# A change to a kernel

A Trainium2 kernel in raw Bass for eight cores. Each change is traced through the code before it is run; then its result is given, and at the end why.

## The inputs

From the reference program:

~~~python
kernel_name = 'mk_prb_d1_jaxref_2048_968005'
def setup_inputs(seed: int = 0):
    np.random.seed(seed)
    _w = jnp.asarray
    def _L0_attn_setup():
        import jax, jax.numpy as jnp
        import numpy as np
        HIDDEN = 2048
        INTER = 4096
        KCONV = 4096
        DT_RANK = 128
        SSM_N = 16
        B_SZ, SEQ = (2, 4096)
        key = jax.random.key(seed)
        ks = jax.random.split(key, 8)
        s = 0.02
        return {'hidden_states': jax.random.normal(ks[0], (B_SZ, SEQ, HIDDEN), jnp.float32), 'W_in': jax.random.normal(ks[1], (2 * INTER, HIDDEN), jnp.float32) * s, 'conv_w': jax.random.normal(ks[2], (INTER, KCONV), jnp.float32) * s, 'W_x': jax.random.normal(ks[3], (DT_RANK + 2 * SSM_N, INTER), jnp.float32) * s, 'W_dt': jax.random.normal(ks[4], (INTER, DT_RANK), jnp.float32) * s, 'b_dt': jax.random.normal(ks[5], (INTER,), jnp.float32) * s, 'D': jnp.ones((INTER,), jnp.float32), 'W_out': jax.random.normal(ks[6], (HIDDEN, INTER), jnp.float32) * s}
    _L0_attn_in = _L0_attn_setup()
    def _L0_ffn_setup():
        import jax, jax.numpy as jnp
        import numpy as np
        B, P = (32, 256)
        DIMS = [2048, 4096, 4096, 2048]
        key = jax.random.key(seed)
        ks = jax.random.split(key, 7)
        def lin(k, fan_out, fan_in):
            s = 1.0 / np.sqrt(fan_in)
            return jax.random.uniform(k, (fan_out, fan_in), jnp.float32, -s, s)
        return {'classifier_input': jax.random.normal(ks[0], (B, P, DIMS[0]), jnp.float32), 'W1': lin(ks[1], DIMS[1], DIMS[0]), 'b1': jax.random.uniform(ks[2], (DIMS[1],), jnp.float32, -0.02, 0.02), 'W2': lin(ks[3], DIMS[2], DIMS[1]), 'b2': jax.random.uniform(ks[4], (DIMS[2],), jnp.float32, -0.02, 0.02), 'W3': lin(ks[5], DIMS[3], DIMS[2]), 'b3': jax.random.uniform(ks[6], (DIMS[3],), jnp.float32, -0.02, 0.02)}
    _L0_ffn_in = _L0_ffn_setup()
    _d = {
        "L0_attn_hidden_states": _L0_attn_in["hidden_states"],
        "L0_attn_W_in": _L0_attn_in["W_in"],
        "L0_attn_conv_w": _L0_attn_in["conv_w"],
        "L0_attn_W_x": _L0_attn_in["W_x"],
        "L0_attn_W_dt": _L0_attn_in["W_dt"],
        "L0_attn_b_dt": _L0_attn_in["b_dt"],
        "L0_attn_D": _L0_attn_in["D"],
        "L0_attn_W_out": _L0_attn_in["W_out"],
        "L0_ffn_W1": _L0_ffn_in["W1"],
        "L0_ffn_b1": _L0_ffn_in["b1"],
        "L0_ffn_W2": _L0_ffn_in["W2"],
        "L0_ffn_b2": _L0_ffn_in["b2"],
        "L0_ffn_W3": _L0_ffn_in["W3"],
        "L0_ffn_b3": _L0_ffn_in["b3"],
    }
    _x0 = _d["L0_attn_hidden_states"]
    _d["L0_attn_hidden_states"] = jax.random.normal(jax.random.fold_in(jax.random.key(seed), 1), (1, 8192, 2048), dtype=_x0.dtype)
    del _x0
    return _d
~~~

## The kernel

This version passes the check below. Parts that the changes do not touch are left out, as marked.

~~~python
import numpy as np
import ml_dtypes
from contextlib import ExitStack
import concourse.bass as bass
import concourse.mybir as mybir
from concourse.bass_utils import run_bass_kernel_spmd
F32 = mybir.dt.float32
F16 = mybir.dt.float16
BF16 = mybir.dt.bfloat16
AF = mybir.ActivationFunctionType
ALU = mybir.AluOpType
HID = 2048
INTER = 4096
SEQ = 8192
N_CORES = 8
TC = SEQ // N_CORES
NT = TC // 128
TH = 512
NPAIR = 16
WNAME = ["WX", "WZ", "W1", "WC", "W2", "WO", "W3"]
KTILES = [8, 8, 8, 16, 16, 16, 16]
PAIRS = [16, 16, 16, 16, 16, 8, 8]
BASE = [0, 16, 32, 48, 64, 80, 88]
KIND = ["copy", "silu", "relu", "gate", "relu", "out", "out"]
DST = ["X1S", "ZS", "H1S", "GS", "H2S"]
SRC = {3: "X1S", 4: "H1S", 5: "GS", 6: "H2S"}
NG = sum(PAIRS)
L = NG - 1
G16 = BASE[3]
GO = BASE[5]
BLK = {"11": 0, "22": 1, "12": 2, "21": 3}
XSUM = {1: ("11", "22", ALU.add), 3: ("12", "22", ALU.subtract), 4: ("21", "11", ALU.subtract),
        6: ("12", "11", ALU.add), 7: ("21", "22", ALU.add)}
WSUM = {5: (0, 1, ALU.add), 2: (2, 3, ALU.add), 1: (0, 3, ALU.add),
        6: (2, 0, ALU.subtract), 7: (1, 3, ALU.subtract)}
LAND = {"22": 5, "11": 2, "12": 6, "21": 7}
SLOT = {3: {5: 4, 2: 5, 1: 0, 6: 6, 7: 3, 3: 1, 4: 2}}
for _s in (4, 5, 6):
    _c = SLOT[_s - 1]
    SLOT[_s] = {5: _c[5], 2: _c[2], 1: _c[1], 6: _c[3], 7: _c[4], 3: _c[6], 4: _c[7]}
TR_ORDER = [(j, q) for j in range(NT) for q in ((0, 1) if j < 4 else (1, 0))]
TR_NO = {jq: i + 1 for i, jq in enumerate(TR_ORDER)}
TR_BANK = {(0, 0): 0, (0, 1): 1, (1, 0): 2, (1, 1): 3, (2, 0): 4, (2, 1): 5, (3, 0): 6, (3, 1): 7,
# ... lines 44 to 51 stand in the diff
    return sum(g >= b for b in BASE) - 1
def raw_base(g):
    return (g % 6) * 4096
def raw_sem(g):
    return 2 * (g % 6)
def raw_val(g):
    return 16 * (g // 6 + 1)
def done(g):
    return g - 1
Q0, Q1, QL = 2, G16 // 2 - 1, NG // 2 - 1
QFIRST = [b // 2 for b in BASE[3:]]
INNER = (5, 2, 1)
DEEP = (5, 2, 1)
A_OF = {1: ("A", 0), 2: ("A", 1), 3: ("S", 3), 4: ("A", 3), 5: ("S", 0), 6: ("S", 1), 7: ("S", 2)}
B_OF = {1: ("B", 0, 0), 2: ("B", 1, 0), 3: ("B", 1, 1), 4: ("T", 3), 5: ("T", 0), 6: ("T", 1), 7: ("T", 2)}
IN_ORDER = {1: 1, 3: 2, 2: 3, 4: 4}
HOME = {5: (0, 3), 2: (1, 4), 1: (2, 5)}
SCRATCH = {5: 6, 1: 6, 2: 7}
def nested(m, q):
    if q <= Q1:
        return q >= Q0
    since = q - max(f for f in QFIRST if f <= q)
# ... lines 74 to 90 left out
WSLOT = {}
for _q in range(G16 // 2, QL + 1):
# ... lines 93 to 95 left out
    else:
        if _q == G16 // 2 + 1:
            _new = dict(zip([(_a, 0), (_a, 1), (_b, 0), (_b, 1)], range(8, 12)))
        else:
            _new = {(_a, 0): WSLOT[(_b - 4, 2)], (_a, 1): WSLOT[(_a - 4, 0)],
                    (_b, 0): WSLOT[(_b - 4, 0)], (_b, 1): WSLOT[(_b - 4, 1)]}
        _new.update({(_a, 2): WSLOT[(_a - 2, 3)], (_a, 3): WSLOT[(_b - 2, 3)],
                     (_b, 2): WSLOT[(_a - 2, 2)], (_b, 3): WSLOT[(_a - 2, 1)]})
    WSLOT.update(_new)
WLOAD = {}
_n = [G16 // 6] * 12
for _q in range(G16 // 2, QL + 1):
    for _i in (0, 1, 2, 3):
        for _g in (2 * _q, 2 * _q + 1):
            _n[WSLOT[(_g, _i)]] += 1
            WLOAD[(_g, _i)] = _n[WSLOT[(_g, _i)]]
# ... lines 112 to 122 left out
UNO = {u: n for n, u in enumerate(USES)}
def first(n):
    q, m, i = USES[n]
    return q - max(f for f in QFIRST if f <= q) == (1 if m == 1 else 2)
# ... lines 127 to 133 left out
def first_use(m, i, q):
    return UNO[(max(f for f in QFIRST if f <= q) + (1 if m == 1 else 2), m, i)]
# ... lines 136 to 156 left out
def build_program():
    nc = bass.Bass("TRN2", target_bir_lowering=False)
    dram = {}
    def din(name, shape, dt):
        dram[name] = nc.dram_tensor(name, shape, dt, kind="ExternalInput")
    din("X", [TC, HID], F32)
    din("XT", [HID, TC], F32)
    for w, nk, np_ in zip(WNAME, KTILES, PAIRS):
        din(w, [128, np_ * 4 * nk * 128], F16)
    din("CONST", [128, 113], F32)
    din("IDH", [128, 128], BF16)
    dram["OUT"] = nc.dram_tensor("OUT", [HID, TC], F32, kind="ExternalOutput")
    dram["TS"] = nc.dram_tensor("TS", [128, 9 * 2048], BF16, kind="Internal")
    for name in DST:
        dram[name] = nc.dram_tensor(name, [128, 4 * 16 * TH], BF16, kind="Internal")
    with ExitStack() as ctx:
        def sb(name, cols, dt):
            return ctx.enter_context(nc.sbuf_tensor(name, [128, cols], dt))
        def sem(name):
            return ctx.enter_context(nc.semaphore(name))
        sF = sb("sF", 7 * 8192, BF16)
        sW = sb("sW", 9 * 4096, F16)
        sM = sb("sM", 5120, F32)
        sST = sb("sST", NT * 32, F32)
        sCN = sb("sCN", 113, F32)
        sID = sb("sID", 128, BF16)
        sP5 = sb("sP5", 512, F32)
        ps = [ctx.enter_context(nc.psum_tensor(f"ps{b}", [128, 512], F32)) for b in range(8)]
        s_const, s_ident = sem("const"), sem("ident")
        s_x = [sem(f"x{j}") for j in range(NT)]
        s_wr = [sem(f"wr{i}") for i in range(12)]
        s_q = [sem(f"q{i}") for i in range(4)]
        s_ts = [sem(f"ts{i}") for i in range(4)]
        s_blk = {b: sem(f"blk{b}") for b in BLK}
        s_next = {b: sem(f"next{b}") for b in BLK}
        s_z = [sem(f"z{i}") for i in range(3)]
        s_st = [sem(f"st{i}") for i in range(3)]
        s_xcopy = sem("xcopy")
        s_res = [sem(f"res{u}") for u in range(2)]
        s_ring = [sem(f"ring{i}") for i in range(8)]
        s_end = [sem(f"end{u}") for u in range(2)]
        s_tr, s_std = sem("tr"), sem("std")
        s_m = {m: sem(f"m{m}") for m in (5, 2, 1, 3, 4, 6, 7)}
        s_ia = {m: sem(f"ia{m}") for m in INNER}
        s_ib = {m: sem(f"ib{m}") for m in INNER}
        s_ic = {m: sem(f"ic{m}") for m in INNER}
        s_id = {m: sem(f"id{m}") for m in INNER}
        s_bn, s_mean, s_neg = sem("bn"), sem("mean"), sem("neg")
        s_normd, s_evd = sem("normd"), sem("evd")
        s_w = {m: sem(f"w{m}") for m in (5, 2, 1, 6, 7)}
        s_ws = {m: sem(f"ws{m}") for m in INNER}
        s_xt = {m: sem(f"xt{m}") for m in INNER}
        s_i12 = {m: sem(f"i12_{m}") for m in INNER}
        s_i22 = {m: sem(f"i22_{m}") for m in INNER}
        s_f = {m: sem(f"f{m}") for m in (1, 3, 4, 6, 7)}
        s_d, s_e, s_c22, s_c11 = sem("d"), sem("e"), sem("c22"), sem("c11")
        s_gate = {b: sem(f"gate{b}") for b in BLK}
        s_resadd = sem("resadd")
        s_ln, s_rstd, s_nmr = sem("ln"), sem("rstd"), sem("nmr")
        s_norma, s_eva, s_open = sem("norma"), sem("eva"), sem("open")
        s_s2 = sem("s2")
        s_i11 = {m: sem(f"i11_{m}") for m in INNER}
        s_i21 = {m: sem(f"i21_{m}") for m in INNER}
        s_out = {b: sem(f"out{b}") for b in BLK}
# ... lines 221 to 235 left out
        def xt(j):
            if j < 6:
                return f_f32(4 + j // 2, j % 2)
            return sW[:, (j - 2) * 4096:(j - 1) * 4096].bitcast(F32)
        def xtm(j):
            return sM[:, (j % 4) * 1024:(j % 4 + 1) * 1024].bitcast(BF16)
        def stat(j, a, b):
            return sST[:, j * 32 + a:j * 32 + b]
# ... lines 244 to 254 left out
        def blk(g, i):
            c0 = WSLOT[(g, i)] * 2048
# ... lines 257 to 281 left out
        def ts_at(m, i):
            c0 = (INNER.index(m) * 3 + i - 2) * 2048
            return dram["TS"][:, c0:c0 + 2048]
# ... lines 285 to 304 left out
        def act_rows(name, p):
            return dram[name][:, :].rearrange("p (b k t) -> p b k t", b=4, k=16)[:, :, p, :]
        def out_at(g, b):
            r0 = (int(b[0]) - 1) * 1024 + (g - BASE[layer(g)]) * 128
            c0 = (int(b[1]) - 1) * 512
            return dram["OUT"][r0:r0 + 128, c0:c0 + 512]
        def whole(e, m, g):
            if nested(m, g // 2):
                e.wait_ge((s_ic, s_id)[g % 2][m], nth(m, g // 2))
            else:
                e.wait_ge(s_m[m], plain(m, g))
        def landed(e, s, b):
            if s == 3:
                e.wait_ge(s_blk[b], 16)
            else:
                e.wait_ge(s_next[b], 16 * (s - 3))
        def buffer_free(e, k):
            q, m, i = USES[k]
            e.wait_ge({2: s_ib, 3: s_ic, 4: s_id}[i][m], nth(m, q))
            if stored(k):
                e.wait_ge(s_ts[k % 4], 16 * store_count(k))
            made = [XNO[(q, m, j)] for j in (3, 4) if i == 2 and (q, m, j) in XNO]
            if made:
# ... lines 328 to 333 stand in the diff
                c0 = ((g - BASE[layer(g)]) * 4 + 2 * a) * n
                e.dma_start(sW[:, raw_base(g) + 2 * a * n:raw_base(g) + (2 * a + 2) * n],
                            dram[WNAME[layer(g)]][:, c0:c0 + 2 * n]).then_inc(s_wr[raw_sem(g) + a], 16)
            for j in range(4):
                load_x(j)
            load_w(0, 0)
            load_w(0, 1)
            load_x(4)
            load_x(5)
            load_w(1, 0)
            load_w(1, 1)
            load_x(6)
            load_x(7)
            for g in (2, 3):
                load_w(g, 0)
                load_w(g, 1)
            e.wait_ge(s_norma, NORM_A[6])
            load_w(4, 0)
            load_w(4, 1)
            e.wait_ge(s_normd, NORM_D[(7, 0)])
            load_w(5, 0)
            load_w(5, 1)
# ... lines 356 to 363 left out
            def load_block(g, i):
                c0 = ((g - BASE[layer(g)]) * 4 + i) * 2048
                e.dma_start(blk(g, i), dram[WNAME[layer(g)]][:, c0:c0 + 2048]).then_inc(s_wr[WSLOT[(g, i)]], 16)
            def load_next(s, b):
                o = BLK[b] * 8192
                e.dma_start(block(s, b), dram[SRC[s]][:, o:o + 8192]).then_inc(s_next[b], 16)
# ... lines 370 to 384 left out
            for i0, gs in ((0, (2 * q, 2 * q + 1)), (2, (2 * q, 2 * q + 1)), (0, (2 * q + 2, 2 * q + 3))):
                for g in gs:
                    for i in (i0, i0 + 1):
                        e.wait_ge(s_m[7], done(G16 - 6 + WSLOT[(g, i)] // 2))
                        load_block(g, i)
            for q in range(G16 // 2, QL + 1):
                g0, g1, N, M = 2 * q, 2 * q + 1, q + 1, q + 2
                x1 = nested(1, q)
                xn = N <= QL and nested(5, N)
# ... lines 394 to 397 left out
                if x1 and first(UNO[(q, 1, 2)]):
                    for i in (2, 3, 4):
                        store_sum(UNO[(q, 1, i)])
                if N in QFIRST:
# ... lines 402 to 407 left out
                if x1:
# ... lines 409 to 412 left out
                if N in QFIRST:
                    e.wait_ge(s_m[3], done(g1))
                    load_next(layer(g0) + 1, "12")
                if x1:
                    refill(UNO[(q, 1, 3)])
                if xn and first(UNO[(N, 5, 2)]):
# ... lines 419 to 423 left out
                if N in QFIRST:
                    e.wait_ge(s_m[4], done(g1))
                    load_next(layer(g0) + 1, "21")
                if x1:
                    refill(UNO[(q, 1, 4)])
                new = xn and first(UNO[(N, 5, 2)])
# ... lines 430 to 432 left out
                if new:
                    store_sum(UNO[(N, 2, 2)])
                if xn:
# ... lines 436 to 441 left out
                if xn:
                    if new:
# ... lines 444 to 448 left out
                if xn:
                    if new:
                        store_sum(UNO[(N, 2, 3)])
                    refill(UNO[(N, 5, 4)])
                if M in QFIRST:
# ... lines 454 to 461 left out
                if xn:
                    refill(UNO[(N, 2, 3)])
                    if new:
# ... lines 465 to 475 left out
        def pool_program(e):
# ... lines 477 to 482 left out
            def load_blk(s, b):
                o = BLK[b] * 8192
                e.dma_start(block(s, b), dram[SRC[s]][:, o:o + 8192]).then_inc(s_blk[b], 16)
# ... lines 486 to 488 left out
            x1 = dram["X1S"][:, :].rearrange("p (b k t) -> p b k t", b=4, k=16)
            for s, last, sel in ((2, (1, "21"), slice(0, 4, 3)), (0, (1, "22"), slice(1, 3))):
                e.wait_ge(s_open, STD_NO[last])
                for g in range(2):
                    e.dma_start(x1[:, sel, g, :],
                                stg(s).rearrange("p (b g t) -> p b g t", b=2, g=2)[:, :, g, :]).then_inc(s_st[s], 16)
            for p in range(2, GO):
                if p == G16 - 2:
                    whole(e, 5, G16 - 1)
                    whole(e, 2, G16 - 1)
                    load_blk(3, "12")
                    whole(e, 1, G16 - 1)
                    load_blk(3, "21")
                kind = KIND[layer(p)]
                if kind == "gate":
                    e.wait_ge(s_gate["11"], p - G16 + 1)
                    e.wait_ge(s_gate["22"], p - G16 + 1)
                elif kind == "copy":
                    e.wait_ge(s_c11, done(p))
                    e.wait_ge(s_out["21"], done(p))
                else:
                    e.wait_ge(s_out["11"], p - 15 if p < G16 else p - 31)
# ... lines 511 to 518 stand in the diff
                if G16 <= p + 2 < G16 + NPAIR:
                    if p + 2 == G16:
                        stored(2 * NPAIR - 1)
                    e.wait_ge(s_st[(p - 1) % 3], st_val(p - 1))
                    load_z(p + 2)
            def add(g, b):
                t = tile_no(g, b)
                if b in ("12", "21"):
                    e.wait_ge(s_out[b], done(g) - NPAIR)
                else:
                    e.wait_ge({"22": s_c22, "11": s_c11}[b], done(g))
                if g >= BASE[6]:
                    e.wait_ge(s_ring[t], ring_val(g - PAIRS[5]))
                e.dma_start(out_at(g, b), tile(g, b), accum_op=ALU.add).then_inc(s_ring[t], 16)
            e.wait_ge(s_xcopy, 16 * NT)
            for q in range(GO // 2, QL + 1):
# ... lines 535 to 540 stand in the diff
                if q + 1 in QFIRST or q == QL:
                    if g1 < L:
                        add(g1, "22")
                    add(g0, "11")
                else:
                    add(g0, "11")
                    add(g1, "22")
                if g1 < L:
                    add(g1, "11")
            for g in (L - 1, L):
                for b in ("12", "21", "22", "11"):
                    e.wait_ge(s_ring[tile_no(g, b)], ring_val(g if g < L or b in ("12", "21") else g - 2))
        def tensor_program(e):
            def transposes(j):
                for q in ((0, 1) if j < 4 else (1, 0)):
                    if j in NORM_A:
                        e.wait_ge(s_norma, NORM_A[j])
                    else:
                        e.wait_ge(s_normd, NORM_D[(j, q)])
                    b = TR_BANK[(j, q)]
                    for old in TR_ORDER[:TR_NO[(j, q)] - 1]:
                        if TR_BANK[old] == b and j >= 4 and old[0] >= j - 2:
                            if old in EVD:
# ... lines 564 to 571 left out
            def std(g, blk):
# ... lines 573 to 577 left out
                e.wait_ge(s_wr[raw_sem(g) + i], raw_val(g))
# ... lines 579 to 588 left out
            def product(g, m, bank):
# ... lines 590 to 593 left out
                if m in (3, 4) and s >= 3:
                    i = {3: 0, 4: 3}[m]
                    e.wait_ge(s_wr[WSLOT[(g, i)]], 16 * WLOAD[(g, i)])
                elif m in (3, 4):
                    e.wait_ge(s_wr[raw_sem(g) + m - 3], raw_val(g))
# ... lines 599 to 748 left out
            for q in range(G16 // 2, QL + 1):
                g0, g1, N = 2 * q, 2 * q + 1, q + 1
                last = N in QFIRST or N > QL
# ... lines 752 to 777 left out
                    inner_a(N, 5)
                    product_6(g1)
                    inner_b(N, 5)
                    product_7(g1)
                    inner_a(N, 2)
                    inner_c(N, 5)
                    inner_b(N, 2)
                    product_3(2 * N)
                    inner_d(N, 5)
                    inner_c(N, 2)
                    product_3(2 * N + 1)
                    inner_d(N, 2)
                    product_4(2 * N)
                else:
                    product_5(2 * N)
                    product_6(g1)
                    product_7(g1)
                    product_2(2 * N)
                    product_5(2 * N + 1)
                    product_3(2 * N)
                    product_2(2 * N + 1)
                    product_3(2 * N + 1)
                    product_4(2 * N)
        def vector_program(e):
# ... lines 802 to 807 stand in the diff
            def negmean(j):
                e.wait_ge(s_mean, j + 1)
                e.tensor_scalar(stat(j, 29, 30), stat(j, 24, 25), -1.0, None, ALU.mult).then_inc(s_neg, 1)
            def norm(j, lo, n):
                e.wait_ge(s_rstd, j + 1)
                if j >= 4:
                    e.wait_ge(s_tr, TR_NO[(j - 4, 1)])
                e.tensor_scalar(xtm(j)[:, lo:lo + n], xt(j)[:, lo:lo + n], stat(j, 24, 25), stat(j, 27, 28),
                                ALU.subtract, ALU.mult).then_inc(s_normd, 1)
            def evac(j, q):
                e.wait_ge(s_tr, TR_NO[(j, q)])
                dst = XN[f"{q + 1}{j // 4 + 1}"].rearrange("p (k t) -> p k t", k=8)
                src = ps[TR_BANK[(j, q)]][:].bitcast(BF16).rearrange("p (k t) -> p k t", k=8)
                e.tensor_copy(dst[:, :, (j % 4) * 128:(j % 4 + 1) * 128], src).then_inc(s_evd, 1)
            def strip(m, t):
                a, b, op = XSUM[m]
                o, x, y = (v.rearrange("p (k t) -> p k t", k=8)[:, :, t * 128:(t + 1) * 128]
                           for v in (FORM0[m], XN[a], XN[b]))
                e.tensor_tensor(o, x, y, op).then_inc(s_f[m], 1)
            def pieces(s, m, n):
                a, b, op = XSUM[m]
                o, x, y = (form(s, m), XN[a], XN[b]) if s == 0 else (form(s, m), block(s, a), block(s, b))
                w = (4096 if s == 0 else 8192) // n
# ... lines 831 to 833 left out
            def w_sum(g, m):
                a, b, op = WSUM[m]
                if m in (5, 2, 1):
                    e.wait_ge(s_wr[raw_sem(g) + (0 if m == 5 else 1)], raw_val(g))
# ... lines 838 to 845 left out
            def w_loaded(g, i):
                e.wait_ge(s_wr[WSLOT[(g, i)]], 16 * WLOAD[(g, i)])
# ... lines 848 to 851 left out
            def sum_2(g):
                w_loaded(g, 2)
                w_loaded(g, 3)
                e.tensor_tensor(blk(g, 2), blk(g, 2), blk(g, 3), ALU.add).then_inc(s_w[2], 1)
# ... lines 856 to 869 left out
            def sum_7(g):
                used(5, g // 2)
                e.wait_ge(s_w[1], done(g))
                e.tensor_tensor(blk(g, 1), blk(g, 1), blk(g, 0), ALU.subtract).then_inc(s_w[7], 1)
# ... lines 874 to 885 left out
            def inner_sum(q, m, i):
                a11, a12, a21, a22 = (w_quarter(q, m, k) for k in range(4))
                s1, s2, s3, s4 = (w_inner(q, m, j) for j in (5, 6, 7, 3))
                n = nth(m, q)
                k, mm = SUM_USES[SUM_USES.index((q, m)) - 1]
                e.wait_ge({1: s_ia, 2: s_ib, 3: s_ic, 4: s_ic}[i][mm], nth(mm, k))
                e.wait_ge(s_ws[mm], 4 * nth(mm, k))
                e.wait_ge(s_w[m], done(2 * q + 1))
                if i in (2, 4):
                    e.wait_ge(s_ws[m], 4 * n - 4 + i - 1 - (i == 4))
                out, a, b, op = {1: (s1, a21, a22, ALU.add), 2: (s2, s1, a11, ALU.subtract),
                                 3: (s3, a11, a21, ALU.subtract), 4: (s4, a12, s2, ALU.subtract)}[i]
                e.tensor_tensor(out, a, b, op).then_inc(s_ws[m], 1)
            def token_sum(q, m, i):
                s = layer(2 * q)
                b11, b12, b21, b22 = (x_quarter(q, m, k // 2, k % 2) for k in range(4))
                if i == 1:
                    e.wait_ge(s_m[m], plain(m, 2 * q - 1))
                    for k in {5: (1, 3, 7), 2: (1, 4, 6), 1: (1,)}[m]:
                        e.wait_ge(s_f[k], fbase(k, s) + 4)
                    e.tensor_tensor(b12, b12, b11, ALU.subtract).then_inc(s_xt[m], 1)
                    return
                n = UNO[(q, m, i)]
                if not first(n) and not kept(n):
                    return
                if n >= 4:
                    buffer_free(e, n - 4)
                else:
                    for k in (2, 1):
                        e.wait_ge(s_id[k], nth(k, Q1))
                        e.wait_ge(s_ws[k], 4 * nth(k, Q1))
                if i == 2:
                    e.wait_ge(s_xt[m], XNO[USES[first_use(m, 2, q)][:2] + (1,)])
                elif (q, m, 2) in XNO:
                    e.wait_ge(s_xt[m], XNO[(q, m, 2)])
                else:
                    k = UNO[(q, m, 2)]
                    e.wait_ge(s_q[k % 4], 16 * load_count(k))
                out, t2 = x_inner_sum(q, m, i), x_inner_sum(q, m, 2)
                a, b = {2: (b22, b12), 3: (t2, b11), 4: (b21, t2)}[i]
                e.tensor_tensor(out, a, b, ALU.subtract).then_inc(s_xt[m], 1)
# ... lines 927 to 935 left out
            def inner_12(q, m):
                e.wait_ge(s_ib[m], nth(m, q))
                e.wait_ge(s_i11[m], 2 * nth(m, q))
                e.wait_ge({5: s_c22, 2: s_c11, 1: s_e}[m], done(2 * q - 2))
                e.tensor_tensor(ps[HOME[m][0]][:, 256:512], ps[SCRATCH[m]][:, 0:256], p5_buf(m),
                                ALU.add).then_inc(s_i12[m], 1)
            def inner_22(q, m):
                e.wait_ge(s_ic[m], nth(m, q))
                e.wait_ge({5: s_c22, 2: s_c11, 1: s_e}[m], done(2 * q - 1))
                e.tensor_tensor(ps[HOME[m][1]][:, 256:512], ps[SCRATCH[m]][:, 0:256], p5_buf(m),
                                ALU.add).then_inc(s_i22[m], 1)
# ... lines 947 to 955 left out
            def gate(g, b, src):
# ... lines 957 to 959 left out
                e.scalar_tensor_tensor(dst, src, sCN[:, dcol:dcol + 1], dst, ALU.mult, ALU.mult).then_inc(s_gate[b], 1)
# ... lines 961 to 971 left out
            def b3_at(g, b):
                col = 97 + (int(b[0]) - 1) * 8 + g - BASE[6]
                return sCN[:, col:col + 1]
# ... lines 975 to 990 left out
            def close6(g):
                kind = KIND[layer(g)]
                src = ps[banks(g)[0]][:]
                e.wait_ge(s_m[6], done(g))
                e.wait_ge(s_e, done(g))
                if kind == "out":
                    close_out(g, "22", src)
                    return
                if kind == "copy":
                    if g != 4:
                        e.wait_ge(s_st[g % 3], st_val(g - 3))
                    out = stg(g % 3, BLK["22"])
                else:
                    out = fbuf(g % 2)
                    gate_done(g - 2, "22")
                e.tensor_tensor(out, src, e_buf(g % 2), ALU.add).then_inc(s_c22, 1)
                if kind == "gate":
                    e.wait_ge(s_c22, done(g))
                    gate(g, "22", fbuf(g % 2))
            def close7(g):
                kind = KIND[layer(g)]
                src = ps[banks(g)[1]][:]
                e.wait_ge(s_m[7], done(g))
                if kind == "out":
                    close_out(g, "11", src)
                    return
                out = stg(g % 3, BLK["11"]) if kind == "copy" else e_buf(g % 2)
                e.tensor_tensor(out, src, e_buf(g % 2), ALU.add).then_inc(s_c11, 1)
                if kind == "gate":
                    e.wait_ge(s_c11, done(g))
                    gate(g, "11", e_buf(g % 2))
            def gate_12(g):
                if KIND[layer(g)] == "gate":
                    e.wait_ge(s_m[3], done(g))
                    e.wait_ge(s_z[g % 3], 16 * ((g - G16) // 3 + 1))
                    gate(g, "12", ps[banks(g)[0]][:])
            def gate_21(g):
                if KIND[layer(g)] == "gate":
                    e.wait_ge(s_m[4], done(g))
                    gate(g, "21", ps[banks(g)[1]][:])
            def blocks(s, *bs):
# ... lines 1032 to 1048 stand in the diff
            negmean(4)
            stats(5)
            negmean(5)
            stats(6)
            negmean(6)
            evac(4, 0)
            stats(7)
            evac(5, 0)
            norm(7, 1024, 1024)
            norm(7, 0, 1024)
            evac(7, 1)
            evac(7, 0)
            for t in range(4):
                if t == 0:
                    e.wait_ge(s_eva, EVA[(4, 1)])
                    e.wait_ge(s_evd, EVD[(3, 0)])
                if t == 1:
                    e.wait_ge(s_eva, EVA[(5, 1)])
                if t == 2:
                    e.wait_ge(s_eva, EVA[(6, 1)])
                if t == 3:
                    e.wait_ge(s_evd, EVD[(7, 1)])
                strip(1, t)
            w_sum(2, 5)
            w_sum(2, 2)
            w_sum(2, 1)
            for t in range(4):
                if t == 2:
                    e.wait_ge(s_eva, EVA[(6, 0)])
                if t == 3:
                    e.wait_ge(s_evd, EVD[(7, 0)])
                strip(3, t)
# ... lines 1081 to 1087 stand in the diff
            x_inner_sums(1)
            make_d(2)
            w_sum(3, 1)
            make_e(2)
            w_sum(2, 6)
            w_sum(2, 7)
            e.wait_ge(s_std, STD_NO[(1, "22")])
            e.wait_ge(s_f[3], 4)
            pieces(0, 6, 2)
            make_d(3)
            make_e(3)
            e.wait_ge(s_f[4], 2)
            pieces(0, 7, 2)
            w_sum(4, 5)
            w_sum(5, 5)
            w_inner_sums(2, 5)
            close6(2)
            w_sum(3, 6)
            w_sum(4, 2)
            w_sum(5, 2)
            close7(2)
            w_inner_sums(2, 2)
            inner_12(2, 5)
# ... lines 1111 to 1113 left out
            close6(3)
            inner_22(2, 5)
            inner_12(2, 2)
            w_inner_sums(2, 1)
            for q in range(Q0, Q1 + 1):
                g0, g1 = 2 * q, 2 * q + 1
                make_d(g0)
                close7(g0 - 1)
                inner_22(q, 2)
# ... lines 1123 to 1126 left out
                inner_12(q, 1)
# ... lines 1128 to 1130 left out
                inner_22(q, 1)
# ... lines 1132 to 1139 left out
                close6(g0)
                if q < Q1:
                    w_inner_sums(q + 1, 2)
                else:
                    sum_2(G16)
                w_sum(g1, 7)
                close7(g0)
                if q < Q1:
                    inner_12(q + 1, 5)
                    w_sum(g0 + 2, 1)
                    w_sum(g1 + 2, 1)
                    close6(g1)
                    inner_22(q + 1, 5)
                    inner_12(q + 1, 2)
# ... lines 1154 to 1187 left out
            sum_2(G16 + 1)
            close6(G16 - 1)
            close7(G16 - 1)
            form_3(3)
            first_sums(G16 // 2)
            for q in range(G16 // 2, QL + 1):
                g0, g1, N = 2 * q, 2 * q + 1, q + 1
                n0, n1 = 2 * N, 2 * N + 1
                s = layer(g0)
                x1 = nested(1, q)
                if q in QFIRST:
# ... lines 1199 to 1202 left out
                    sum_7(g0)
                    gate_21(g1)
                    form_7(s)
                    sum_5(n0)
                    make_e(g1)
                    close6(g0)
                    sum_6(g1)
                    close7(g0)
                    sum_7(g1)
                    sum_5(n1)
                    sum_2(n0)
                    close6(g1)
                    sum_2(n1)
                    close7(g1)
                    if nested(1, N):
                        for i in (1, 2, 3, 4):
                            token_sum(N, 1, i)
                    make_d(n0)
                    sum_1(n0)
                    gate_12(n0)
                    make_d(n1)
                    sum_1(n1)
                    if nested(1, N):
                        inner_sum(N, 1, 1)
                    gate_12(n1)
                elif N in QFIRST or N > QL:
                    if x1:
                        inner_sum(q, 1, 2)
                        sum_6(g0)
                        inner_sum(q, 1, 3)
                        inner_sum(q, 1, 4)
                        token_sum(q, 1, 3)
# ... lines 1235 to 1238 left out
                    if x1:
                        inner_12(q, 1)
                    sum_7(g0)
                    gate_21(g1)
                    if x1:
                        token_sum(q, 1, 4)
                        inner_22(q, 1)
                    sum_7(g1)
                    make_e(g0)
                    close6(g0)
                    if N <= QL:
                        sum_5(n0)
# ... lines 1251 to 1254 left out
                    close6(g1)
                    if N <= QL:
                        sum_5(n1)
                        sum_2(n0)
                    close7(g0)
                    close7(g1)
                    if N <= QL:
                        sum_2(n1)
                        form_3(s + 1)
                        first_sums(N)
                else:
                    xn = nested(5, N)
                    new = xn and first(UNO[(N, 5, 2)])
                    if x1:
                        inner_sum(q, 1, 2)
                        sum_6(g0)
                        inner_sum(q, 1, 3)
                        inner_sum(q, 1, 4)
                    else:
                        sum_6(g0)
                    if x1 and not first(UNO[(q, 1, 2)]):
                        token_sum(q, 1, 3)
                    if x1 and new:
                        inner_12(q, 1)
                    sum_7(g0)
                    gate_21(g0)
                    if x1 and not new:
                        inner_12(q, 1)
                    sum_5(n0)
                    if new:
                        token_sum(N, 5, 1)
                    elif x1 and not first(UNO[(q, 1, 2)]):
# ... lines 1287 to 1300 stand in the diff
                    sum_6(g1)
                    if xn:
                        inner_sum(N, 5, 3)
# ... lines 1304 to 1332 stand in the diff
                        inner_22(N, 2)
                    make_d(n0)
                    if nested(1, N) and not first(UNO[(N, 1, 2)]):
                        token_sum(N, 1, 2)
                    sum_1(n1)
                    if nested(1, N):
                        inner_sum(N, 1, 1)
                    make_d(n1)
                    gate_12(n1)
        def scalar_program(e):
            def rstd(j):
                e.wait_ge(s_mean, j + 1)
                e.activation(stat(j, 26, 27), stat(j, 25, 26), AF.Ln, bias=sCN[:, 96:97],
                             scale=1.0).then_inc(s_ln, 1)
                e.wait_ge(s_ln, j + 1)
                e.activation(stat(j, 27, 28), stat(j, 26, 27), AF.Exp, bias=0.0, scale=-0.5).then_inc(s_rstd, 1)
            def norm(j):
                n = NORM_A[j]
                e.wait_ge(s_rstd, j + 1)
                e.wait_ge(s_neg, n)
                e.activation(stat(j, 28, 29), stat(j, 29, 30), AF.Copy, bias=0.0,
                             scale=stat(j, 27, 28)).then_inc(s_nmr, 1)
                e.wait_ge(s_nmr, n)
                if j >= 4:
                    e.wait_ge(s_tr, TR_NO[(j - 4, 1)])
                e.activation(xtm(j), xt(j), AF.Identity, bias=stat(j, 28, 29),
                             scale=stat(j, 27, 28)).then_inc(s_norma, 1)
            def evac(j, q):
# ... lines 1361 to 1363 left out
                e.activation(dst[:, :, (j % 4) * 128:(j % 4 + 1) * 128], src, AF.Copy, bias=0.0,
                             scale=1.0).then_inc(s_eva, 1)
            def std_out(g, blk, i, q):
# ... lines 1367 to 1369 left out
                e.activation(stg(i, q), ps[2 * g + int(blk[0]) - 1][:], AF.Copy, bias=0.0,
                             scale=1.0).then_inc(s_open, 1)
            def inner_11(q, m):
                e.wait_ge(s_ia[m], nth(m, q))
                e.wait_ge({5: s_c22, 2: s_c11, 1: s_e}[m], done(2 * q - 2))
                e.activation(ps[HOME[m][0]][:, 0:256], ps[SCRATCH[m]][:, 0:256], AF.Copy, bias=0.0,
                             scale=1.0).then_inc(s_i11[m], 1)
                if q > Q0:
                    e.wait_ge(s_i22[m], nth(m, q) - 1)
                e.activation(p5_buf(m), ps[SCRATCH[m]][:, 256:512], AF.Copy, bias=0.0,
                             scale=1.0).then_inc(s_i11[m], 1)
            def inner_21(q, m):
                e.wait_ge(s_i22[m], nth(m, q))
                e.activation(ps[HOME[m][1]][:, 0:256], ps[SCRATCH[m]][:, 0:256], AF.Copy, bias=0.0,
                             scale=1.0).then_inc(s_i21[m], 1)
            def snap(g):
# ... lines 1386 to 1394 left out
                e.activation(e_buf(g % 2), ps[HOME[m][g % 2]][:], AF.Copy, bias=0.0, scale=1.0).then_inc(s_s2, 1)
            def out(g, b, src):
# ... lines 1397 to 1399 left out
                if kind == "copy" or layer(g) == 5:
                    t = e.activation(dst, src, AF.Copy, bias=0.0, scale=1.0)
                elif kind == "silu":
                    t = e.activation(dst, src, AF.Silu, bias=0.0, scale=1.0)
                elif kind == "out":
                    col = 97 + half * 8 + g - BASE[6]
                    t = e.activation(dst, src, AF.Identity, bias=sCN[:, col:col + 1], scale=1.0)
                else:
                    col = (0 if layer(g) == 2 else 32) + half * 16 + g - BASE[layer(g)]
                    t = e.activation(dst, src, AF.Relu, bias=sCN[:, col:col + 1], scale=1.0)
# ... lines 1410 to 1416 left out
                    e.wait_ge(s_out["22"], GO - 1 - 31)
                elif g != 4:
                    e.wait_ge(s_st[g % 3], st_val(g - 3))
            def out_22(g):
                if KIND[layer(g)] in ("silu", "relu"):
                    e.wait_ge(s_c22, done(g))
                    out(g, "22", fbuf(g % 2))
            def out_11(g):
                if KIND[layer(g)] in ("silu", "relu"):
                    e.wait_ge(s_c11, done(g))
                    out(g, "11", e_buf(g % 2))
            def out_12(g):
                if KIND[layer(g)] != "gate":
                    e.wait_ge(s_m[3], done(g))
                    free(g, "12")
                    out(g, "12", ps[banks(g)[0]][:])
            def out_21(g):
                if KIND[layer(g)] != "gate":
                    e.wait_ge(s_m[4], done(g))
                    if g >= GO:
                        free(g, "21")
                    out(g, "21", ps[banks(g)[1]][:])
# ... lines 1439 to 1445 stand in the diff
            norm(2)
            rstd(3)
            evac(1, 1)
            evac(2, 0)
            evac(2, 1)
            rstd(4)
            norm(4)
            rstd(5)
            std_out(0, "11", 2, 0)
            norm(5)
            evac(4, 1)
            rstd(6)
            std_out(0, "21", 2, 2)
            norm(6)
            evac(5, 1)
            rstd(7)
            std_out(1, "11", 2, 1)
            evac(6, 1)
            evac(6, 0)
            std_out(1, "21", 2, 3)
            std_out(0, "12", 0, 2)
            std_out(0, "22", 0, 0)
# ... lines 1468 to 1471 left out
            for q in range(1, Q1 + 1):
# ... lines 1473 to 1493 left out
                if g1 % 4 == 3 and g1 < 4 * NT:
                    rows = slice((g1 // 4) * 256, (g1 // 4 + 1) * 256)
                    e.dma_start(dram["OUT"][rows, :], dram["XT"][rows, :]).then_inc(s_xcopy, 16)
# ... lines 1497 to 1504 left out
            for q in range(G16 // 2, QL + 1):
                g0, g1, N = 2 * q, 2 * q + 1, q + 1
                n0, n1 = 2 * N, 2 * N + 1
                last = N in QFIRST or N > QL
                x1 = nested(1, q)
                xn = N <= QL and nested(5, N)
                out_21(g0)
                if x1:
                    inner_11(q, 1)
                out_21(g1)
                if x1:
# ... lines 1516 to 1520 left out
                if xn:
                    inner_11(N, 5)
                elif not last:
                    snap(n0)
# ... lines 1525 to 1527 left out
                if xn:
                    inner_11(N, 2)
                    snap(n0)
                    inner_21(N, 5)
                    out_12(n0)
                    snap(n1)
                    inner_21(N, 2)
                    out_12(n1)
                elif N <= QL:
                    if last:
                        snap(n0)
                    snap(n1)
                    out_12(n0)
                    out_12(n1)
# ... lines 1542 to 1563 left out
def kernel(**inputs):
    X = np.asarray(inputs["L0_attn_hidden_states"], np.float32).reshape(SEQ, HID)
# ... lines 1566 to 1592 left out
    for c in range(N_CORES):
        xc = np.ascontiguousarray(X[c * TC:(c + 1) * TC])
        in_maps.append({"X": xc, "XT": np.ascontiguousarray(xc.T), **shared})
# ... lines 1596 to 1598 left out
~~~

## The check

Each version is built for the chip and then run in the instruction-level simulator with its race detector on. The run must end, and the outputs must be finite and agree with the reference within bounds. A version can fail by a data race, a semaphore race, a deadlock, NaN or inf, wrong values, a read of memory that it has not written, or a refusal by the build. The simulator fills memory that was never written with NaN and refuses most reads of bytes that still belong to an earlier tile.

## Change 1, to the kernel above

~~~diff
--- before.py
+++ after.py
@@ -44,8 +44,8 @@
            (4, 1): 4, (4, 0): 5, (5, 1): 6, (5, 0): 7, (6, 1): 4, (6, 0): 5, (7, 1): 6, (7, 0): 7}
 EVD = {jq: i + 1 for i, jq in enumerate([(0, 0), (0, 1), (1, 0), (3, 0), (3, 1), (4, 0), (5, 0), (7, 1), (7, 0)])}
 EVA = {jq: i + 1 for i, jq in enumerate([(1, 1), (2, 0), (2, 1), (4, 1), (5, 1), (6, 1), (6, 0)])}
-NORM_A = {1: 1, 2: 2, 4: 3, 5: 4, 6: 5}
-NORM_D = {(0, 0): 1, (0, 1): 1, (3, 0): 2, (3, 1): 3, (7, 1): 4, (7, 0): 5}
+NORM_A = {0: 1, 1: 2, 2: 3, 4: 4, 5: 5, 6: 6}
+NORM_D = {(3, 0): 1, (3, 1): 2, (7, 1): 3, (7, 0): 4}
 STD_NO = {k: i + 1 for i, k in enumerate(
     [(0, "11"), (0, "21"), (1, "11"), (1, "21"), (0, "12"), (0, "22"), (1, "12"), (1, "22")])}
 def layer(g):
@@ -328,6 +328,11 @@
                 e.wait_ge(s_xt[m], max(made))
         def sync_program(e):
             def load_x(j):
+                if j < 4:
+                    for c in (0, 1024):
+                        e.dma_start(xt(j)[:, c:c + 1024],
+                                    dram["X"][j * 128:(j + 1) * 128, c:c + 1024]).then_inc(s_x[j], 16)
+                    return
                 e.dma_start(xt(j), dram["X"][j * 128:(j + 1) * 128, :]).then_inc(s_x[j], 16)
             def load_w(g, a):
                 n = KTILES[layer(g)] * 128
@@ -511,8 +516,8 @@
                     e.wait_ge(s_out["22"], p - 15 if p < G16 else p - 31)
                 store_pair(p)
                 if p == 2 * NPAIR + 7:
-                    e.wait_ge(s_norma, 4)
-                    e.wait_ge(s_normd, 3)
+                    e.wait_ge(s_norma, NORM_A[5])
+                    e.wait_ge(s_normd, NORM_D[(3, 1)])
                     stored(NPAIR - 1)
                     for b in ("22", "11"):
                         load_blk(3, b)
@@ -535,6 +540,9 @@
                 g0, g1 = 2 * q, 2 * q + 1
                 add(g0, "12")
                 add(g1, "12")
+                if q + 1 == QFIRST[3]:
+                    g, i = g1 + 2, 3
+                    e.wait_ge(s_wr[WSLOT[(g, i)]], 16 * WLOAD[(g, i)])
                 add(g0, "21")
                 add(g1, "21")
                 add(g0, "22")
@@ -802,6 +810,8 @@
             def stats(j):
                 e.wait_ge(s_x[j], 16)
                 for q in range(4):
+                    if q == 2 and j < 4:
+                        e.wait_ge(s_x[j], 32)
                     e.bn_stats(stat(j, q * 6, q * 6 + 6), xt(j)[:, q * 512:(q + 1) * 512]).then_inc(s_bn, 1)
                 e.wait_ge(s_bn, 4 * j + 4)
                 e.bn_aggr(stat(j, 24, 26), stat(j, 0, 24)).then_inc(s_mean, 1)
@@ -1032,17 +1042,17 @@
                 for b in bs:
                     landed(e, s, b)
             stats(0)
+            negmean(0)
             stats(1)
             negmean(1)
-            norm(0, 0, 2048)
             stats(2)
             negmean(2)
             stats(3)
             evac(0, 0)
+            norm(3, 0, 1024)
+            norm(3, 1024, 1024)
             evac(0, 1)
             evac(1, 0)
-            norm(3, 0, 1024)
-            norm(3, 1024, 1024)
             evac(3, 0)
             evac(3, 1)
             stats(4)
@@ -1081,7 +1091,7 @@
             pieces(0, 4, 2)
             w_sum(3, 5)
             w_sum(3, 2)
-            e.wait_ge(s_norma, 4)
+            e.wait_ge(s_norma, NORM_A[5])
             x_inner_sums(5)
             x_inner_sums(2)
             e.wait_ge(s_f[1], 4)
@@ -1287,14 +1297,13 @@
                         token_sum(q, 1, 4)
                     gate_21(g1)
                     sum_5(n1)
-                    if new:
-                        token_sum(N, 5, 2)
+                    if x1 and new:
+                        inner_22(q, 1)
                     if xn:
                         inner_sum(N, 5, 1)
-                        if not new:
-                            token_sum(N, 5, 2)
+                        token_sum(N, 5, 2)
                         inner_sum(N, 5, 2)
-                    if x1:
+                    if x1 and not new:
                         inner_22(q, 1)
                     make_e(g0)
                     close6(g0)
@@ -1304,29 +1313,47 @@
                         inner_sum(N, 5, 4)
                     close7(g0)
                     make_e(g1)
-                    if xn:
+                    if new:
+                        sum_7(g1)
+                        sum_2(n0)
+                        sum_2(n1)
+                        token_sum(N, 2, 1)
+                        inner_sum(N, 2, 1)
+                        inner_12(N, 5)
                         token_sum(N, 5, 3)
-                    sum_7(g1)
-                    sum_2(n0)
-                    if new:
-                        token_sum(N, 2, 1)
-                    close6(g1)
-                    if xn:
-                        inner_12(N, 5)
-                    sum_2(n1)
-                    if xn:
-                        inner_sum(N, 2, 1)
-                    close7(g1)
-                    if xn:
+                        close6(g1)
                         token_sum(N, 2, 2)
+                        inner_sum(N, 2, 2)
+                        close7(g1)
                         token_sum(N, 5, 4)
-                        inner_sum(N, 2, 2)
                         inner_22(N, 5)
                         inner_sum(N, 2, 3)
                         inner_sum(N, 2, 4)
                         token_sum(N, 2, 3)
                         inner_12(N, 2)
                         token_sum(N, 2, 4)
+                    else:
+                        if xn:
+                            token_sum(N, 5, 3)
+                        sum_7(g1)
+                        sum_2(n0)
+                        close6(g1)
+                        if xn:
+                            inner_12(N, 5)
+                        sum_2(n1)
+                        if xn:
+                            inner_sum(N, 2, 1)
+                        close7(g1)
+                        if xn:
+                            token_sum(N, 2, 2)
+                            token_sum(N, 5, 4)
+                            inner_sum(N, 2, 2)
+                            inner_22(N, 5)
+                            inner_sum(N, 2, 3)
+                            inner_sum(N, 2, 4)
+                            token_sum(N, 2, 3)
+                            inner_12(N, 2)
+                            token_sum(N, 2, 4)
                     sum_1(n0)
                     gate_12(n0)
                     if xn:
@@ -1439,7 +1466,9 @@
             e.dma_start(sCN[:], dram["CONST"][:]).then_inc(s_const, 16)
             e.dma_start(sID[:], dram["IDH"][:]).then_inc(s_ident, 16)
             e.wait_ge(s_const, 16)
+            e.activation(stat(0, 30, 31), sCN[:, 96:97], AF.Ln, bias=sCN[:, 96:97], scale=1.0)
             rstd(0)
+            norm(0)
             rstd(1)
             norm(1)
             rstd(2)
~~~

### Trace

1. The hunks, in order.
 - Tables: `NORM_A` gains tile 0 and all its numbers move up by one. `NORM_D` loses tile 0 and its numbers are reduced.
 - `load_x`: for j < 4, two DMAs of 1024 columns each, both `.then_inc(s_x[j], 16)`.
 - Pool: literals 4 and 3 become `NORM_A[5]` and `NORM_D[(3, 1)]`.
 - Pool add loop: one wait on `s_wr` at `q + 1 == QFIRST[3]`.
 - `stats`: an extra wait `s_x[j] >= 32` before chunk 2 when j < 4.
 - Vector prologue: `negmean(0)` added, `norm(0, ...)` removed, `norm(3)` moved up between the evacs.
 - Vector wait on `s_norma` becomes `NORM_A[5]`.
 - Vector main loop: `inner_22(q, 1)`, `token_sum(N, 5, 2)`, `sum_2`, `inner_12(N, 5)` and `close6/7(g1)` are reordered when `new` holds.
 - Scalar: a warm-up `Ln` into `stat(0, 30, 31)`, and `norm(0)` added.

2. Normalisation counts. The scalar order is now norm 0, 1, 2, 4, 5, 6, so `s_norma` and `s_nmr` reach 1 to 6 in that order, as in `NORM_A`. Vector `negmean` runs for 0, 1, 2, 4, 5, 6, so `s_neg >= n` names the right tile. Vector `s_normd` runs (3, cols 0), (3, cols 1024), (7, cols 1024), (7, cols 0), which gives 1, 2, 3, 4 as in `NORM_D`. `NORM_A[5]` is 5, the fifth norm, matching what 4 meant before. The numbers agree.

3. Could the early `norm(3)` deadlock? It waits `s_rstd >= 4`. Scalar reaches `rstd(3)` after `norm(2)`, which needs `negmean(2)` and `stats(3)`'s mean. Both stand ahead of `norm(3)` on the vector queue. `evac(0, 0)` ahead of it needs `s_tr >= 1`, which needs `s_norma >= 1` from `norm(0)`, which needs only `negmean(0)` and `rstd(0)`. No cycle. `xtm(3)` is a quarter of `sM` of its own. `norm(4)` rewrites `xtm(0)` only after `e.wait_ge(s_tr, TR_NO[(j - 4, 1)])`, value 2, and that line still stands in the scalar norm.

4. Warm-up activation. It reads `sCN[:, 96:97]` after `s_const >= 16`, and writes column 30 of tile 0's statistics. The printed uses of `stat` stop at column 29 (`stat(j, 29, 30)`), so none of them reads it. Legal on ScalarE.

5. The split load. For j = 0, sync issues the DMA for columns 0 to 1023 and then the one for 1024 to 2047, with no wait between them. Both add 16 to `s_x[0]`, total 32. Vector does `e.wait_ge(s_x[j], 16)`, then `bn_stats` on columns 0 to 511 and 512 to 1023, then `e.wait_ge(s_x[j], 32)`. Question: does 16 prove that the first half has landed?

6. How the 16 is made up. Each DMA's sixteen increments come from engines that finish independently. These are 128-partition copies, so k is 16 for each. With both in flight, 10 engines done with both halves and the other 6 with neither put the semaphore at 20, and the wait for 16 passes while partitions of the first half are still stale. The Trainium skill's DMA page describes this exact case: two DMAs in flight sharing one semaphore let an intermediate multiple of 16 pass before the earlier DMA has fully landed, and it asks for one semaphore per in-flight slot.

7. Is there an order that saves it? Both DMAs come from the sync queue, but the same page says completion is not FIFO per issuing engine, so queue order gives nothing across the 16 engines. No line makes sync wait for `s_x[j] >= 16` before the second DMA. The wait for 32 closes the second half and everything behind `s_mean`, but it comes after the two `bn_stats` reads of the first half. The value 16 can therefore be met by increments of either transfer. The suspicion stands, four times over, for j = 0 to 3.

8. How other double increments behave: the pool's two stores in `for g in range(2)` on `s_st[s]`, and the eight copies on `s_xcopy`, awaited as a whole with `16 * NT`. The printed `s_xcopy` wait uses only the total. `stats` awaits a partial sum, which is a new kind of wait. For j >= 4 a single DMA still gives 16, and the wait for 32 is skipped.

9. The pool wait. `QFIRST` is [24, 32, 40, 44], so it fires at q = 43, with g = 89 and i = 3. `WSLOT[(89, 3)]` is the slot of (86, 1). That load needs the uses of block 86,1, whose `sum_7` and product 7 come in the same trip. The pool has already issued the "12" adds of 86 and 87 by then; the "21", "22" and "11" adds are held. Those would be needed by later tile reuse, and nothing printed makes product 7 of 86 depend on them. The sync lines that issue this load are left out, so the step rests there: no cycle shows.

10. The vector reorder when `new` (N = f + 2). `sum_2(n0)` and `sum_2(n1)` move before `close6(g1)`. They wait for loads into slots of blocks of g0 and g1; for (n1, 3) that is the slot of (g0, 1), read by product 7 of g0, which `close7(g0)` has already awaited. `inner_12(N, 5)` now precedes `close6(g1)`. It waits `s_ib[5]`, `s_i11[5]` and `s_c22 >= done(g0)`, and writes bank 0, columns 256 to 511; `close6(g0)` is earlier. On TensorE `inner_b(N, 5)` comes after `product_6(g1)`, whose `sum_6(g1)` stands earlier on the vector queue. Bank 3 of `inner_22(N, 5)` is still written after `close6(g1)`.

11. Token sums. Within m = 5 the order stays 1, 2, 3, 4, and within m = 2 it stays 1, 2, 3, 4, so counts on `s_xt[m]` keep their meaning. `inner_sum(N, 2, 1)` waits `s_ia[5]` and `s_ws[5]`, the latter satisfied by `inner_sum(N, 5, 4)`, which is still earlier. `inner_22(q, 1)` moves earlier but still follows `inner_12(q, 1)`. No fault shows here.

12. Weighing. The reorders, renumbering and warm-up trace clean on the printed lines, with some sync lines unseen. The `s_x` sharing is met first, at `stats(0)`, the opening vector instruction: a wait for 16 on a semaphore to which two unordered DMAs each add 16. The reads behind it would also race with the first half's write, but the root is a wait that different increments can meet. A semaphore race is the forecast. What tempers it is that a checker might order same-queue transfers.

Verdict before the run: it fails with a semaphore race (chance of passing: 19 in 100).

### Result

The version failed with a semaphore race.

~~~text
SemaphoreRace: DVE (I-13883) waits for semaphore $102 x0 >= 16, which can be met by SP (I-46) (incremented it to 16) and also by SP (I-47) (incremented it to 32): on hardware the wait may pass after either.
~~~

## Trying a fix

Steps 5 to 7 of the trace found this fault. Semaphore $102 is `x0`; I-46 and I-47 are the two sync loads of tile 0, raising it to 16 and 32, and DVE I-13883 is the first wait in `stats(0)`. The second half needs its own semaphore for each of the four tiles.

~~~diff
--- before.py
+++ after.py
@@ -185,4 +185,5 @@
         s_const, s_ident = sem("const"), sem("ident")
         s_x = [sem(f"x{j}") for j in range(NT)]
+        s_xh = [sem(f"xh{j}") for j in range(4)]
         s_wr = [sem(f"wr{i}") for i in range(12)]
         s_q = [sem(f"q{i}") for i in range(4)]
@@ -330,7 +331,7 @@
             def load_x(j):
                 if j < 4:
-                    for c in (0, 1024):
+                    for c, s in ((0, s_x), (1024, s_xh)):
                         e.dma_start(xt(j)[:, c:c + 1024],
-                                    dram["X"][j * 128:(j + 1) * 128, c:c + 1024]).then_inc(s_x[j], 16)
+                                    dram["X"][j * 128:(j + 1) * 128, c:c + 1024]).then_inc(s[j], 16)
                     return
                 e.dma_start(xt(j), dram["X"][j * 128:(j + 1) * 128, :]).then_inc(s_x[j], 16)
@@ -812,5 +813,5 @@
                 for q in range(4):
                     if q == 2 and j < 4:
-                        e.wait_ge(s_x[j], 32)
+                        e.wait_ge(s_xh[j], 16)
                     e.bn_stats(stat(j, q * 6, q * 6 + 6), xt(j)[:, q * 512:(q + 1) * 512]).then_inc(s_bn, 1)
                 e.wait_ge(s_bn, 4 * j + 4)
~~~

Each half now has a semaphore raised by one DMA only, so both waits for 16 name one transfer. The readers behind `s_mean` still follow both waits. Four more semaphores should fit: roughly 135 are visible or added, against 256 less what is reserved. The main risk is a second fault in the reordered vector loop or the new pool wait, which the first message could have hidden, since some of their partner lines are left out. Chance of passing: 77 in 100.

The patched version passed the check.

The run confirms that a semaphore of its own for each right half closes the reported race, and that no second fault showed in the check; the patched version was not run on a chip. The patch cures the fault: both halves may still be in flight together, and `stats` still starts on the left one. It adds four semaphores and gives up no part of the change. The pool wait and the vector reorder passed together and are not proven one by one.

## Why change 1 failed

A wait for at least a count proves one transfer only if increments of another transfer cannot stand in for its own in that count. The rule comes from the message and from the Trainium skill's DMA page.

Before the change, one DMA per tile raised `s_x[j]`, so 16 was its full count. A chip could be harmed too: that page reports stale partitions measured on trn2 in this pattern. This kernel on a chip is not run.

The trace in hindsight. The forecast was right. Steps 5 to 7 decided it, and they hold.

Step 10 is false in saying that `sum_2(n0)` moves before `close6(g1)`: the removed lines show it there already, after `sum_7(g1)`, and of the two only `sum_2(n1)` changes sides. Step 3 is false in calling `xtm(3)` a quarter of `sM`: it is 1024 of 5120 columns, a fifth, though it is still a range that no other `xtm(j)` with j below 4 shares. Neither slip touches the verdict. Step 11 holds: when `new` holds, the token sums keep their order within each m, so the counts stand.

Steps 9 and 10 leaned on left-out sync lines and on the unprinted bodies of `inner_b` and `product_6`. The patched version keeps the pool wait, the reorder, the renumbering and the warm-up `Ln`, so those doubts are closed for the check.

To carry over. When one load is split into two DMAs and the reader starts on the first part, check that the other part's increments cannot help to meet the wait for the first. A semaphore for each part does that, and so does issuing the second DMA only after a wait for the first one's full count. With both in flight on one semaphore, a wait for less than their total proves neither transfer.
